# Ordering of the residual and ELU tail on the vector engine in the pipelined GNN and GAT kernel, drain trips included

A Trainium2 kernel in raw Bass, reviewed for correctness before it was run.

## The reference

~~~python
import numpy as np
import jax
import jax.numpy as jnp
def _softmax(x, axis=-1):
    return jax.nn.softmax(x, axis=axis)
def _gelu(x):
    return jax.nn.gelu(x, approximate=True)
def _silu(x):
    return jax.nn.silu(x)
def _sigmoid(x):
    return jax.nn.sigmoid(x)
def _layernorm(x, axis=-1, eps=1e-05):
    m = jnp.mean(x, axis=axis, keepdims=True)
    v = jnp.var(x, axis=axis, keepdims=True)
    return (x - m) / jnp.sqrt(v + eps)
def _scatter_add(tgt, idx, src, axis=0):
    return tgt.at[idx].add(src)
def _segment_sum(src, seg, n):
    return jax.ops.segment_sum(src, seg, n)
kernel_name = 'mk_adj_resnorm_d2_adj_r2_d4aa5c'
def setup_inputs(seed: int=0):
    np.random.seed(seed)
    _w = jnp.asarray
    def _rec_inputs():
        import jax
        import jax.numpy as jnp
        _gk = jax.random.key(seed)
        x = -0.0002928 + 1 * jax.random.normal(jax.random.fold_in(_gk, 1), (16, 512, 128), jnp.float32)
        _a = jax.random.bernoulli(jax.random.fold_in(_gk, 2), 0.015625, (16, 512, 512))
        adj = _a.astype(jnp.int32)
        return (x, adj)
    x, adj = _rec_inputs()
    def _L0_gnn_setup():
        import jax, jax.numpy as jnp
        import numpy as np
        OUT = 128
        NUM_LAYERS = 3
        def _gru_cell(inp, h, w_ih, w_hh, b_ih, b_hh):
            gi = inp @ w_ih.T + b_ih
            gh = h @ w_hh.T + b_hh
            i_r, i_z, i_n = jnp.split(gi, 3, axis=-1)
            h_r, h_z, h_n = jnp.split(gh, 3, axis=-1)
            r = jax.nn.sigmoid(i_r + h_r)
            z = jax.nn.sigmoid(i_z + h_z)
            n = jnp.tanh(i_n + r * h_n)
            return (1.0 - z) * n + z * h
        key = jax.random.key(seed)
        ks = jax.random.split(key, 8)
        B, N, D = (32, 256, 128)
        x = jax.random.normal(ks[0], (B, N, D), dtype=jnp.float32)
        adj = jax.random.randint(ks[1], (B, N, N), 0, 2, dtype=jnp.int32)
        s = 1.0 / np.sqrt(OUT)
        weight = jax.random.uniform(ks[2], (NUM_LAYERS, OUT, OUT), jnp.float32, -s, s)
        w_ih = jax.random.uniform(ks[3], (3 * OUT, OUT), jnp.float32, -s, s)
        w_hh = jax.random.uniform(ks[4], (3 * OUT, OUT), jnp.float32, -s, s)
        b_ih = jax.random.uniform(ks[5], (3 * OUT,), jnp.float32, -s, s)
        b_hh = jax.random.uniform(ks[6], (3 * OUT,), jnp.float32, -s, s)
        return {'x': x, 'adj': adj, 'weight': weight, 'w_ih': w_ih, 'w_hh': w_hh, 'b_ih': b_ih, 'b_hh': b_hh}
    _L0_gnn_all = _L0_gnn_setup()
    _L0_gnn_in = {k: v for k, v in _L0_gnn_all.items() if k in ('weight', 'w_ih', 'w_hh', 'b_ih', 'b_hh')}
    del _L0_gnn_all
    def _L1_gnn_setup():
        import jax, jax.numpy as jnp
        import numpy as np
        B, N, F_IN, F_OUT = (8, 1024, 128, 128)
        ALPHA = 0.2
        NEG_BIG = -9000000000000000.0
        key = jax.random.key(seed)
        k1, k2, k3, k4 = jax.random.split(key, 4)
        x = jax.random.normal(k1, (B, N, F_IN), dtype=jnp.float32)
        adj = jax.random.randint(k2, (B, N, N), 0, 2, dtype=jnp.int32)
        gain = 1.414
        lim_W = gain * np.sqrt(6.0 / (F_IN + F_OUT))
        W = jax.random.uniform(k3, (F_IN, F_OUT), dtype=jnp.float32, minval=-lim_W, maxval=lim_W)
        lim_a = gain * np.sqrt(6.0 / (2 * F_OUT + 1))
        a = jax.random.uniform(k4, (2 * F_OUT, 1), dtype=jnp.float32, minval=-lim_a, maxval=lim_a)
        return {'x': x, 'adj': adj, 'W': W, 'a': a}
    _L1_gnn_all = _L1_gnn_setup()
    _L1_gnn_in = {k: v for k, v in _L1_gnn_all.items() if k in ('W', 'a')}
    del _L1_gnn_all
    return {'x': x, 'adj': adj, 'L0_gnn_weight': _L0_gnn_in['weight'], 'L0_gnn_w_ih': _L0_gnn_in['w_ih'], 'L0_gnn_w_hh': _L0_gnn_in['w_hh'], 'L0_gnn_b_ih': _L0_gnn_in['b_ih'], 'L0_gnn_b_hh': _L0_gnn_in['b_hh'], 'L1_gnn_W': _L1_gnn_in['W'], 'L1_gnn_a': _L1_gnn_in['a']}
def reference(x, adj, L0_gnn_weight, L0_gnn_w_ih, L0_gnn_w_hh, L0_gnn_b_ih, L0_gnn_b_hh, L1_gnn_W, L1_gnn_a):
    import jax
    import jax.numpy as jnp
    def _L0_gnn_ref(x, adj, weight, w_ih, w_hh, b_ih, b_hh):
        import jax, jax.numpy as jnp
        import numpy as np
        OUT = 128
        NUM_LAYERS = 3
        def _gru_cell(inp, h, w_ih, w_hh, b_ih, b_hh):
            gi = inp @ w_ih.T + b_ih
            gh = h @ w_hh.T + b_hh
            i_r, i_z, i_n = jnp.split(gi, 3, axis=-1)
            h_r, h_z, h_n = jnp.split(gh, 3, axis=-1)
            r = jax.nn.sigmoid(i_r + h_r)
            z = jax.nn.sigmoid(i_z + h_z)
            n = jnp.tanh(i_n + r * h_n)
            return (1.0 - z) * n + z * h
        A = (adj != 0).astype(x.dtype)
        h = x
        L = weight.shape[0]
        for i in range(L):
            m = jnp.einsum('bnd,de->bne', h, weight[i])
            aggr = jnp.einsum('bst,bsd->btd', A, m)
            h = _gru_cell(aggr, h, w_ih, w_hh, b_ih, b_hh)
        return h
    def _L1_gnn_ref(x, adj, W, a):
        import jax, jax.numpy as jnp
        import numpy as np
        B, N, F_IN, F_OUT = (8, 1024, 128, 128)
        ALPHA = 0.2
        NEG_BIG = -9000000000000000.0
        h = jnp.einsum('bnf,fo->bno', x, W)
        a1 = a[:F_OUT, 0]
        a2 = a[F_OUT:, 0]
        s1 = h @ a1
        s2 = h @ a2
        e = jax.nn.leaky_relu(s1[:, :, None] + s2[:, None, :], negative_slope=ALPHA)
        att = jnp.where(adj > 0, e, jnp.float32(NEG_BIG))
        att = jax.nn.softmax(att, axis=1)
        h_prime = jnp.einsum('bij,bjo->bio', att, h)
        return jax.nn.elu(h_prime)
    x = _layernorm(x + _L0_gnn_ref(x, adj, L0_gnn_weight, L0_gnn_w_ih, L0_gnn_w_hh, L0_gnn_b_ih, L0_gnn_b_hh), axis=-1)
    x = _layernorm(x + _L1_gnn_ref(x, adj, L1_gnn_W, L1_gnn_a), axis=-1)
    return x
_drawn_inputs = setup_inputs
def setup_inputs(seed=0):
    import zlib
    import numpy as np
    out = dict(_drawn_inputs(seed))
    spreads = {}
    factors = {}
    for name, (base, spread) in spreads.items():
        noise = np.random.default_rng([zlib.crc32(name.encode()), seed]).standard_normal(out[name].shape)
        drawn = base * np.exp(spread * noise) if base else spread * noise
        out[name] = jnp.asarray(drawn.astype(out[name].dtype))
    for name, factor in factors.items():
        out[name] = (out[name] * factor).astype(out[name].dtype)
    return out
~~~

## The kernel before

This version failed with a data race:

~~~text
RaceCondition: Single-core race (core 0)
READ(res) without proper synchronization with prior op WRITE(res) which is DVE instruction #1213, but this READ is only synchronized with DVE instructions through #1212.
Prior Instruction I-2532 : DVE TensorScalarPtr wait:S[q_made]>=16 out=[dt.float32@res_set:[[512, 128], [1, 512]]] in=[dt.float32@p_in_set:[[512, 128], [1, 512]], 0, dt.float32@x1_set:[[512, 128], [1, 512]]] op0=AluOpType.max reverse0=False op1=AluOpType.add reverse1=False apply_transpose=False is_tensor_scalar_addr=False is_scalar_tensor_tensor=True is_tensor_tensor_scan=False negate_second_output=False  update:S[res_made]++1
Current Instruction I-2534 : DVE TensorScalarPtr wait:S[elu_exp]>=16 out=[dt.float32@y2_set:[[512, 128], [1, 512]]] in=[dt.float32@elu_e_set:[[512, 128], [1, 512]], -1, dt.float32@res_set:[[512, 128], [1, 512]]] op0=AluOpType.add reverse0=False op1=AluOpType.add reverse1=False apply_transpose=False is_tensor_scalar_addr=False is_scalar_tensor_tensor=True is_tensor_tensor_scan=False negate_second_output=False  update:S[y2_made]++1
~~~

~~~python
from contextlib import ExitStack
import concourse.bass as bass
from concourse import mybir
def gnn_gat_kernel(nc, x, adj, weight, w_ih, w_hh, b_ih, b_hh, gat_w, gat_a, out):
    f32, f32r, bf16, i32 = mybir.dt.float32, mybir.dt.float32r, mybir.dt.bfloat16, mybir.dt.int32
    ALU, ACT = mybir.AluOpType, mybir.ActivationFunctionType
    B, N, D = x.shape
    P = 128
    NT = N // P
    LAYERS = weight.shape[0]
    GATES = 3
    RING = 5
    LAG = LAYERS
    BIG = float(2 ** 53)
    ALPHA = 0.2
    EPS = 1e-5
    def is_int(t):
        return not isinstance(t, bass.RuntimeValue)
    def has_layer(t, k):
        return not is_int(t) or 0 <= t - k < B
    def has_gat(t):
        return not is_int(t) or 0 <= t - LAG < B
    def had_gat(t):
        return not is_int(t) or has_gat(t - 1)
    def has_nat(t, k):
        return not is_int(t) or 1 <= t <= B
    def slot(t, k):
        q = LAYERS * t - LAYERS + (LAYERS - 1 - k)
        if is_int(t):
            q += (1 if t == 0 else 0) - (1 if t == B + 1 else 0)
        return q
    def turn(t, k):
        return 2 * t - 2 + k
    def split_count(t, k):
        return 2 * t + (1 - k)
    x_t = x.rearrange("b (s p) d -> b p s d", p=P)
    adj_t = adj.rearrange("b (s p) n -> b p s n", p=P)
    out_t = out.rearrange("b (s p) d -> b p s d", p=P)
    ctx = ExitStack()
    with ctx:
        def sb(name, shape, dt=f32):
            return ctx.enter_context(nc.sbuf_tensor(name, shape, dt))
        def sem(name):
            return ctx.enter_context(nc.semaphore(name))
        ident = sb("ident", [P, P])
        ident_r = sb("ident_r", [P, P], f32r)
        mask_eye = sb("mask_eye", [P, P], bf16)
        w_nat = sb("w_nat", [P, LAYERS, D])
        wih_nat = sb("wih_nat", [P, GATES, D])
        whh_nat = sb("whh_nat", [P, GATES, D])
        rows = sb("rows", [8, P])
        cols = sb("cols", [P, 8])
        w_T = sb("w_T", [P, LAYERS, D])
        wih_T = sb("wih_T", [P, GATES * D])
        gatw = sb("gatw", [P, D])
        gatw_T = sb("gatw_T", [P, D])
        a_wide = sb("a_wide", [P, 2, P])
        whh_hi = sb("whh_hi", [P, GATES * D], f32r)
        whh_lo = sb("whh_lo", [P, GATES * D], f32r)
        wc_hi = sb("wc_hi", [P, LAYERS, GATES * D], f32r)
        wc_lo = sb("wc_lo", [P, LAYERS, GATES * D], f32r)
        wa1_hi = sb("wa1_hi", [P, P], f32r)
        wa1_lo = sb("wa1_lo", [P, P], f32r)
        wa2x4 = sb("wa2x4", [P, D])
        half_b = sb("half_b", [P, GATES])
        tick = sb("tick", [P, 8])
        eps = sb("eps", [P, NT])
        minus_half = sb("minus_half", [P, NT])
        x_nat = sb("x_nat", [P, NT, D])
        x_res = sb("x_res", [P, NT, D])
        adj_in = sb("adj_in", [P, NT, N], i32)
        edge = sb("edge", [P, RING, NT, N], f32r)
        off = sb("off", [P, RING, NT, N], bf16)
        hT = sb("hT", [P, LAYERS + 1, N])
        hT_hi = sb("hT_hi", [P, LAYERS, N], f32r)
        hT_lo = sb("hT_lo", [P, LAYERS, N], f32r)
        h_nat = sb("h_nat", [P, LAYERS, 2, NT * D], f32r)
        agg_hi = sb("agg_hi", [P, N], f32r)
        agg_lo = sb("agg_lo", [P, N], f32r)
        hn = sb("hn", [P, N])
        tr = sb("tr", [P, N])
        tz = sb("tz", [P, N])
        t1 = sb("t1", [P, N])
        t2 = sb("t2", [P, N])
        nn = sb("nn", [P, N])
        dd = sb("dd", [P, N])
        ee = sb("ee", [P, N])
        y1 = sb("y1", [P, NT, D])
        y2 = sb("y2", [P, NT, D])
        stats = sb("stats", [P, 2, NT, 6])
        mv = sb("mv", [P, 2, NT, 2])
        var_eps = sb("var_eps", [P, 2, NT])
        rstd = sb("rstd", [P, 2, NT])
        x1 = sb("x1", [P, NT, D])
        x1T_hi = sb("x1T_hi", [P, N], f32r)
        x1T_lo = sb("x1T_lo", [P, N], f32r)
        s2_junk = sb("s2_junk", [P, NT, D])
        s2x4 = sb("s2x4", [P, NT])
        relu4 = sb("relu4", [P, 2, N])
        neg_e = sb("neg_e", [P, 2, N])
        neg_max = sb("neg_max", [P, NT])
        prob = sb("prob", [P, NT, N])
        col_sum = sb("col_sum", [P, NT])
        inv_sum = sb("inv_sum", [P, NT])
        x1_div = sb("x1_div", [P, NT, D])
        yT = sb("yT", [P, N])
        elu_q = sb("elu_q", [P, NT * D])
        elu_e = sb("elu_e", [P, NT * D])
        res = sb("res", [P, NT * D])
        out_nat = sb("out_nat", [P, NT, D])
        def bank(name, n=512, dt=f32):
            return ctx.enter_context(nc.psum_tensor(name, [P, n], dt))
        p_agg = bank("p_agg")
        p_hn = bank("p_hn")
        p_r = bank("p_r")
        p_z = bank("p_z")
        p_in = bank("p_in")
        p_turn = bank("p_turn", 2 * N, f32r)
        p_gat = bank("p_gat")
        p_xT = p_turn[:, 0:N].bitcast(f32)
        p_odd = p_turn[:, N:2 * N].bitcast(f32)
        p_score = [p_gat[:, :], p_odd]
        const_in = sem("const_in")
        made_ident = sem("made_ident")
        made_const = sem("made_const")
        const_turned = sem("const_turned")
        const_kept = sem("const_kept")
        const_mul = sem("const_mul")
        const_hi = sem("const_hi")
        const_lo = sem("const_lo")
        x_in = sem("x_in")
        x_res_in = sem("x_res_in")
        adj_loaded = sem("adj_loaded")
        edge_made = sem("edge_made")
        off_made = sem("off_made")
        x_hi_made = sem("x_hi_made")
        x_lo_made = sem("x_lo_made")
        xT_turned = sem("xT_turned")
        xT_kept = sem("xT_kept")
        xT_hi_made = sem("xT_hi_made")
        xT_lo_made = sem("xT_lo_made")
        agg_done = sem("agg_done")
        agg_hi_made = sem("agg_hi_made")
        agg_lo_made = sem("agg_lo_made")
        hn_done = sem("hn_done")
        hn_kept = sem("hn_kept")
        r_done = sem("r_done")
        in_done = sem("in_done")
        z_done = sem("z_done")
        r_tanh = sem("r_tanh")
        z_tanh = sem("z_tanh")
        t1_made = sem("t1_made")
        t2_made = sem("t2_made")
        n_tanh = sem("n_tanh")
        d_made = sem("d_made")
        e_made = sem("e_made")
        h_made = sem("h_made")
        h_hi_made = sem("h_hi_made")
        h_lo_made = sem("h_lo_made")
        nat_turned = sem("nat_turned")
        nat_kept = sem("nat_kept")
        h3_turned = sem("h3_turned")
        y1_made = sem("y1_made")
        y2_made = sem("y2_made")
        stats_made = [sem(f"stats_made{n}") for n in range(2)]
        var_made = [sem(f"var_made{n}") for n in range(2)]
        eps_added = [sem(f"eps_added{n}") for n in range(2)]
        rstd_made = [sem(f"rstd_made{n}") for n in range(2)]
        x1_made = sem("x1_made")
        x1T_turned = sem("x1T_turned")
        x1T_hi_made = sem("x1T_hi_made")
        x1T_lo_made = sem("x1T_lo_made")
        s2_made = sem("s2_made")
        score_done = sem("score_done")
        relu_done = sem("relu_done")
        nege_made = sem("nege_made")
        exp_done = sem("exp_done")
        inv_made = sem("inv_made")
        div_made = sem("div_made")
        att_done = sem("att_done")
        yT_kept = sem("yT_kept")
        gat_done = sem("gat_done")
        q_made = sem("q_made")
        elu_exp = sem("elu_exp")
        res_made = sem("res_made")
        out_made = sem("out_made")
        stored = sem("stored")
        block = ctx.enter_context(nc.Block())
        def run(eng, iteration):
            for t in range(LAG + 1):
                iteration(t)
            with eng.Fori(LAG + 1, B) as t:
                iteration(t)
            for t in range(B, B + LAG + 1):
                iteration(t)
        @block.sync
        def _(sp):
            def load_adj(b):
                sp.dma_start(adj_in[:, :, :], adj_t[b]).then_inc(adj_loaded, 16)
            sp.dma_start(x_nat[:, :, :], x_t[0]).then_inc(x_in, 16)
            load_adj(0)
            loads = [(w_nat[:, :, :], weight.rearrange("l d e -> d l e")),
                     (wih_nat[:, :, :], w_ih.rearrange("(g p) e -> p g e", p=P)),
                     (whh_nat[:, :, :], w_hh.rearrange("(g p) e -> p g e", p=P)),
                     (rows[0:3, :], b_ih.rearrange("(g p) -> g p", p=P)),
                     (rows[3:6, :], b_hh.rearrange("(g p) -> g p", p=P)),
                     (rows[6:8, :], gat_a.rearrange("(g p) o -> g (p o)", p=P)),
                     (gatw[:, :], gat_w)]
            for dst, src in loads:
                sp.dma_start(dst, src).then_inc(const_in, 16)
            def store(b):
                sp.wait_ge(out_made, b + 1)
                sp.dma_start(out_t[b], out_nat[:, :, :]).then_inc(stored, 16)
            def iteration(t):
                if has_layer(t + 1, 0):
                    sp.wait_ge(xT_turned, t + 1)
                    sp.wait_ge(x_lo_made, t + 1)
                    sp.dma_start(x_nat[:, :, :], x_t[t + 1]).then_inc(x_in, 16)
                    sp.wait_ge(edge_made, t + 1)
                    sp.wait_ge(off_made, t + 1)
                    load_adj(t + 1)
                if has_gat(t + 1):
                    if not is_int(t) or t - LAG >= 0:
                        sp.wait_ge(y1_made, t - LAG + 1)
                    sp.dma_start(x_res[:, :, :], x_t[t + 1 - LAG]).then_inc(x_res_in, 16)
                if not is_int(t) or t - LAG >= 1:
                    store(t - LAG - 1)
            for t in range(LAG + 1):
                iteration(t)
            with sp.Fori(LAG + 1, B - 1) as t:
                iteration(t)
            for t in range(B - 1, B + LAG):
                iteration(t)
            store(B - 1)
            sp.wait_ge(stored, 16 * B)
        @block.gpsimd
        def _(pool):
            nc.gpsimd.memset(ident[:, :], 0.0).then_inc(made_ident, 1)
            nc.gpsimd.memset(mask_eye[:, :], 0.0).then_inc(made_ident, 1)
            pool.wait_ge(made_ident, 2)
            for m, v in ((ident, 1.0), (mask_eye, -BIG)):
                nc.gpsimd.affine_select(out=m[:, :], in_=m[:, :], compare_op=ALU.not_equal, fill=v, base=0,
                                        pattern=[[-1, P]], channel_multiplier=1).then_inc(made_ident, 1)
            nc.gpsimd.memset(minus_half[:, :], -0.5).then_inc(made_ident, 1)
            nc.gpsimd.memset(eps[:, :], EPS).then_inc(made_ident, 1)
            pool.wait_ge(made_ident, 6)
            def root(which, count):
                nc.gpsimd.tensor_tensor(var_eps[:, which, :], mv[:, which, :, 1], eps[:, :], ALU.add)\
                    .then_inc(eps_added[which], 1)
                pool.wait_ge(eps_added[which], count)
                return nc.gpsimd.tensor_tensor(rstd[:, which, :], var_eps[:, which, :], minus_half[:, :], ALU.pow)
            def iteration(t):
                b = t - LAG
                if has_gat(t):
                    pool.wait_ge(var_made[0], b + 1)
                    root(0, b + 1).then_inc(rstd_made[0], 1)
                if had_gat(t):
                    pool.wait_ge(var_made[1], b)
                    root(1, b).then_inc(rstd_made[1], 1)
            iteration(LAG)
            with pool.Fori(LAG + 1, B + LAG) as t:
                iteration(t)
            iteration(B + LAG)
        @block.tensor
        def _(pe):
            def split_product(dst, w_hi, w_lo, r_hi, r_lo, start, stop):
                nc.tensor.matmul(dst, w_lo, r_hi, start=start, stop=False)
                nc.tensor.matmul(dst, w_hi, r_lo, start=False, stop=False)
                return nc.tensor.matmul(dst, w_hi, r_hi, start=False, stop=stop)
            pe.wait_ge(made_ident, 5)
            pe.wait_ge(const_in, 16 * 7)
            for k in range(LAYERS):
                nc.tensor.transpose(p_agg[:, k * P:(k + 1) * P], w_nat[:, k, :], ident[:, :])
            nc.tensor.transpose(p_agg[:, 3 * P:4 * P], gatw[:, :], ident[:, :]).then_inc(const_turned, 1)
            for g in range(GATES):
                nc.tensor.transpose(p_hn[:, g * P:(g + 1) * P], wih_nat[:, g, :], ident[:, :])
            nc.tensor.transpose(p_hn[:, 3 * P:3 * P + 8], rows[:, :], ident[0:8, 0:8]).then_inc(const_turned, 1)
            for g in range(GATES):
                last = nc.tensor.transpose(p_r[:, g * P:(g + 1) * P], whh_nat[:, g, :], ident[:, :])
            last.then_inc(const_turned, 1)
            pe.wait_ge(const_kept, 6)
            for k, dst in enumerate((p_z, p_in, p_gat)):
                nc.tensor.matmul(dst[:, 0:GATES * D], w_T[:, k, :], wih_T[:, :], start=True, stop=True)\
                    .then_inc(const_mul, 1)
            nc.tensor.matmul(p_xT[:, 0:P], gatw_T[:, :], a_wide[:, 0, :], start=True, stop=True)\
                .then_inc(const_mul, 1)
            nc.tensor.matmul(p_odd[:, 0:D], a_wide[:, 1, :], gatw_T[:, :], start=True, stop=True)\
                .then_inc(const_mul, 1)
            pe.wait_ge(const_hi, 6)
            pe.wait_ge(const_lo, 5)
            def layer(t, k, between=None):
                q, b = slot(t, k), t - k
                later = not (is_int(t) and q == 0)
                if k == 0:
                    pe.wait_ge(x_hi_made, b + 1)
                    pe.wait_ge(x_lo_made, b + 1)
                    pe.wait_ge(edge_made, b + 1)
                else:
                    pe.wait_ge(nat_kept, turn(t if k == 1 else t - 1, k - 1) + 1)
                if later:
                    pe.wait_ge(agg_lo_made, q)
                for s in range(NT):
                    for part in (1, 0):
                        last = nc.tensor.matmul(p_agg[:, :], h_nat[:, k, part, s * D:(s + 1) * D],
                                                edge[:, b % RING, s, :],
                                                start=(s == 0 and part == 1), stop=(s == NT - 1 and part == 0))
                last.then_inc(agg_done, 1)
                if k == 0:
                    pe.wait_ge(xT_hi_made, b + 1)
                    pe.wait_ge(xT_lo_made, b + 1)
                h = (hT_hi[:, k, :], hT_lo[:, k, :])
                def w(hi, lo, g):
                    return hi[:, g * D:(g + 1) * D], lo[:, g * D:(g + 1) * D]
                if later:
                    pe.wait_ge(hn_kept, q)
                split_product(p_hn[:, :], *w(whh_hi, whh_lo, 2), *h, True, True).then_inc(hn_done, 1)
                if later:
                    pe.wait_ge(r_tanh, q)
                split_product(p_r[:, :], *w(whh_hi, whh_lo, 0), *h, True, False)
                if later:
                    pe.wait_ge(z_tanh, q)
                split_product(p_z[:, :], *w(whh_hi, whh_lo, 1), *h, True, False)
                if between:
                    between()
                pe.wait_ge(agg_hi_made, q + 1)
                pe.wait_ge(agg_lo_made, q + 1)
                a = (agg_hi[:, :], agg_lo[:, :])
                wc = (wc_hi[:, k, :], wc_lo[:, k, :])
                split_product(p_r[:, :], *w(*wc, 0), *a, False, True).then_inc(r_done, 1)
                if later:
                    pe.wait_ge(t2_made, q)
                if k == LAYERS - 1 and had_gat(t):
                    pe.wait_ge(res_made, t - LAG)
                split_product(p_in[:, :], *w(*wc, 2), *a, True, True).then_inc(in_done, 1)
                split_product(p_z[:, :], *w(*wc, 1), *a, False, True).then_inc(z_done, 1)
            def to_nat(t, k):
                src = t - 1 if k == 0 else t
                pe.wait_ge(h_hi_made, split_count(src, k))
                pe.wait_ge(h_lo_made, split_count(src, k))
                if k == 0:
                    if not is_int(t) or t >= 2:
                        pe.wait_ge(nat_kept, turn(t - 1, 1) + 1)
                    else:
                        pe.wait_ge(xT_lo_made, t)
                else:
                    if has_layer(t, 0):
                        pe.wait_ge(xT_lo_made, t + 1)
                    pe.wait_ge(nat_kept, turn(t, 0) + 1)
                    if has_gat(t):
                        pe.wait_ge(nege_made, NT * (t - LAG) + NT)
                for part, src_T in ((0, hT_hi), (1, hT_lo)):
                    for s in range(NT):
                        last = nc.tensor.transpose(p_turn[:, part * N + s * P:part * N + (s + 1) * P],
                                                   src_T[:, k + 1, s * P:(s + 1) * P], ident_r[:, :])
                last.then_inc(nat_turned, 1)
            def scores(t, tiles):
                b = t - LAG
                if tiles[0] == 0:
                    pe.wait_ge(x1T_hi_made, b + 1)
                    pe.wait_ge(x1T_lo_made, b + 1)
                    if has_nat(t, 0):
                        pe.wait_ge(nat_kept, turn(t, 0) + 1)
                for j in tiles:
                    if j >= 2:
                        pe.wait_ge(nege_made, NT * b + j - 1)
                    dst = p_score[j % 2]
                    split_product(dst, wa1_hi[:, :], wa1_lo[:, :], x1T_hi[:, :], x1T_lo[:, :], True, False)
                    for s in range(NT):
                        last = nc.tensor.matmul(dst[:, s * P:(s + 1) * P],
                                                off[:, b % RING, s, j * P:(j + 1) * P], mask_eye[:, :],
                                                start=False, stop=(s == NT - 1))
                    last.then_inc(score_done, 1)
            def iteration(t):
                b = t - LAG
                if has_gat(t):
                    pe.wait_ge(h_made, slot(t - 1, 2) + 1)
                    if not is_int(t) or b > 0:
                        pe.wait_ge(yT_kept, b)
                    for s in range(NT):
                        last = nc.tensor.transpose(p_gat[:, s * P:(s + 1) * P], hT[:, LAYERS, s * P:(s + 1) * P],
                                                   ident[:, :])
                    last.then_inc(h3_turned, 1)
                if has_layer(t, 2):
                    layer(t, 2, (lambda: to_nat(t, 0)) if has_nat(t, 0) else None)
                elif has_nat(t, 0):
                    to_nat(t, 0)
                if has_gat(t):
                    pe.wait_ge(x1_made, b + 1)
                    for s in range(NT):
                        last = nc.tensor.transpose(p_gat[:, s * P:(s + 1) * P], x1[:, s, :], ident[:, :])
                    last.then_inc(x1T_turned, 1)
                if has_layer(t, 1):
                    layer(t, 1, (lambda: scores(t, (0, 1))) if has_gat(t) else None)
                elif has_gat(t):
                    scores(t, (0, 1))
                if has_layer(t, 0):
                    pe.wait_ge(x_in, 16 * (t + 1))
                    if has_nat(t, 0):
                        pe.wait_ge(nat_kept, turn(t, 0) + 1)
                    for s in range(NT):
                        last = nc.tensor.transpose(p_xT[:, s * P:(s + 1) * P], x_nat[:, s, :], ident[:, :])
                    last.then_inc(xT_turned, 1)
                if has_gat(t):
                    scores(t, (2, 3))
                if has_layer(t, 0):
                    layer(t, 0)
                if has_gat(t):
                    pe.wait_ge(div_made, b + 1)
                    pe.wait_ge(exp_done, NT * b + NT)
                    for j in range(NT):
                        last = nc.tensor.matmul(p_gat[:, :], x1_div[:, j, :], prob[:, j, :],
                                                start=(j == 0), stop=(j == NT - 1))
                    last.then_inc(att_done, 1)
                if has_nat(t, 1):
                    to_nat(t, 1)
                if has_gat(t):
                    pe.wait_ge(yT_kept, b + 1)
                    if has_layer(t, 0):
                        pe.wait_ge(t2_made, slot(t, 0) + 1)
                    for s in range(NT):
                        last = nc.tensor.matmul(p_in[:, s * D:(s + 1) * D], yT[:, s * P:(s + 1) * P], gatw[:, :],
                                                start=True, stop=True)
                    last.then_inc(gat_done, 1)
            run(pe, iteration)
        @block.scalar
        def _(act):
            act.wait_ge(const_turned, 1)
            nc.scalar.activation(w_T[:, :, :], p_agg[:, 0:3 * P].rearrange("p (l d) -> p l d", l=LAYERS),
                                 ACT.Identity).then_inc(const_kept, 1)
            nc.scalar.activation(gatw_T[:, :], p_agg[:, 3 * P:4 * P], ACT.Identity).then_inc(const_kept, 1)
            act.wait_ge(const_turned, 2)
            nc.scalar.activation(wih_T[:, :], p_hn[:, 0:GATES * D], ACT.Identity).then_inc(const_kept, 1)
            nc.scalar.activation(cols[:, :], p_hn[:, 3 * P:3 * P + 8], ACT.Identity).then_inc(const_kept, 1)
            act.wait_ge(const_turned, 3)
            nc.scalar.activation(whh_hi[:, :], p_r[:, 0:GATES * D], ACT.Identity).then_inc(const_hi, 1)
            for k, src in enumerate((p_z, p_in, p_gat)):
                act.wait_ge(const_mul, k + 1)
                nc.scalar.activation(wc_hi[:, k, :], src[:, 0:GATES * D], ACT.Identity).then_inc(const_hi, 1)
            act.wait_ge(const_mul, 4)
            nc.scalar.activation(wa1_hi[:, :], p_xT[:, 0:P], ACT.Identity).then_inc(const_hi, 1)
            act.wait_ge(const_mul, 5)
            nc.scalar.activation(wa2x4[:, :], p_odd[:, 0:D], ACT.Identity, scale=4.0).then_inc(const_hi, 1)
            act.wait_ge(made_const, 3)
            act.wait_ge(const_kept, 6)
            def agg_part(t, k):
                act.wait_ge(agg_done, slot(t, k) + 1)
                nc.scalar.activation(agg_hi[:, :], p_agg[:, :], ACT.Identity).then_inc(agg_hi_made, 1)
            def gate_hn(t, k):
                q = slot(t, k)
                act.wait_ge(hn_done, q + 1)
                if not (is_int(t) and q == 0):
                    act.wait_ge(t1_made, q)
                nc.scalar.activation(hn[:, :], p_hn[:, :], ACT.Identity, bias=half_b[:, 2:3], scale=0.5)\
                    .then_inc(hn_kept, 1)
            def gate_r(t, k):
                act.wait_ge(r_done, slot(t, k) + 1)
                nc.scalar.activation(tr[:, :], p_r[:, :], ACT.Tanh, bias=half_b[:, 0:1], scale=0.5)\
                    .then_inc(r_tanh, 1)
            def gate_z(t, k):
                q = slot(t, k)
                act.wait_ge(z_done, q + 1)
                if not (is_int(t) and q == 0):
                    act.wait_ge(e_made, q)
                nc.scalar.activation(tz[:, :], p_z[:, :], ACT.Tanh, bias=half_b[:, 1:2], scale=0.5)\
                    .then_inc(z_tanh, 1)
            def gate_n(t, k):
                q = slot(t, k)
                act.wait_ge(t2_made, q + 1)
                if not (is_int(t) and q == 0):
                    act.wait_ge(h_made, q)
                nc.scalar.activation(nn[:, :], t2[:, :], ACT.Tanh, bias=cols[:, 2:3]).then_inc(n_tanh, 1)
            def split_h(t, k):
                act.wait_ge(h_made, slot(t, k) + 1)
                nc.scalar.activation(hT_hi[:, k + 1, :], hT[:, k + 1, :], ACT.Identity).then_inc(h_hi_made, 1)
            def keep_nat(t, k):
                act.wait_ge(nat_turned, turn(t, k) + 1)
                nc.scalar.activation(h_nat[:, k + 1, :, :],
                                     p_turn[:, :].bitcast(f32).rearrange("p (h n) -> p h n", h=2), ACT.Identity)\
                    .then_inc(nat_kept, 1)
            def relu_tile(b, j):
                act.wait_ge(score_done, NT * b + j + 1)
                if j >= 2:
                    act.wait_ge(nege_made, NT * b + j - 1)
                nc.scalar.activation(relu4[:, j % 2, :], p_score[j % 2], ACT.Relu,
                                     bias=s2x4[:, j:j + 1], scale=4.0).then_inc(relu_done, 1)
            def exp_tile(b, j):
                act.wait_ge(nege_made, NT * b + j + 1)
                nc.scalar.activation(prob[:, j, :], neg_e[:, j % 2, :], ACT.Exp, bias=neg_max[:, j:j + 1],
                                     scale=-1.0, accum_out=col_sum[:, j:j + 1]).then_inc(exp_done, 1)
            def elu(b):
                act.wait_ge(gat_done, b + 1)
                nc.scalar.activation(elu_q[:, :], p_in[:, :], ACT.Relu, scale=-1.0).then_inc(q_made, 1)
                act.wait_ge(q_made, b + 1)
                nc.scalar.activation(elu_e[:, :], elu_q[:, :], ACT.Exp, scale=-1.0).then_inc(elu_exp, 1)
            def iteration(t):
                b = t - LAG
                if had_gat(t):
                    elu(b - 1)
                if has_layer(t, 2):
                    agg_part(t, 2)
                    gate_hn(t, 2)
                    gate_r(t, 2)
                if has_nat(t, 0):
                    keep_nat(t, 0)
                if has_layer(t, 2):
                    gate_z(t, 2)
                if has_gat(t):
                    act.wait_ge(x1T_turned, b + 1)
                    nc.scalar.activation(x1T_hi[:, :], p_gat[:, :], ACT.Identity).then_inc(x1T_hi_made, 1)
                if has_layer(t, 2):
                    gate_n(t, 2)
                if has_layer(t, 1):
                    agg_part(t, 1)
                    gate_hn(t, 1)
                if has_layer(t, 0):
                    act.wait_ge(x_in, 16 * (t + 1))
                    if not is_int(t) or t >= 1:
                        act.wait_ge(agg_done, slot(t - 1, 0) + 1)
                    nc.scalar.activation(h_nat[:, 0, 0, :].rearrange("p (s d) -> p s d", s=NT), x_nat[:, :, :],
                                         ACT.Identity).then_inc(x_hi_made, 1)
                if has_gat(t):
                    act.wait_ge(s2_made, b + 1)
                    relu_tile(b, 0)
                    relu_tile(b, 1)
                if has_layer(t, 1):
                    gate_r(t, 1)
                if has_gat(t):
                    exp_tile(b, 0)
                if has_layer(t, 1):
                    gate_z(t, 1)
                if has_gat(t):
                    exp_tile(b, 1)
                if has_layer(t, 1):
                    gate_n(t, 1)
                if has_layer(t, 0):
                    act.wait_ge(xT_turned, t + 1)
                    if not is_int(t) or t >= 1:
                        act.wait_ge(d_made, slot(t - 1, 0) + 1)
                    nc.scalar.activation(hT_hi[:, 0, :], p_xT, ACT.Identity).then_inc(xT_hi_made, 1)
                if has_gat(t):
                    relu_tile(b, 2)
                if has_layer(t, 0):
                    act.wait_ge(xT_lo_made, t + 1)
                    nc.scalar.activation(hT[:, 0, :], p_xT, ACT.Identity).then_inc(xT_kept, 1)
                if has_gat(t):
                    relu_tile(b, 3)
                    exp_tile(b, 2)
                if has_layer(t, 1):
                    split_h(t, 1)
                if has_gat(t):
                    exp_tile(b, 3)
                if has_layer(t, 0):
                    agg_part(t, 0)
                    gate_hn(t, 0)
                    gate_r(t, 0)
                    gate_z(t, 0)
                    gate_n(t, 0)
                    split_h(t, 0)
                if has_gat(t):
                    act.wait_ge(att_done, b + 1)
                    nc.scalar.activation(yT[:, :], p_gat[:, :], ACT.Identity).then_inc(yT_kept, 1)
                if has_nat(t, 1):
                    keep_nat(t, 1)
            run(act, iteration)
        @block.vector
        def _(dve):
            dve.wait_ge(made_ident, 5)
            nc.vector.tensor_copy(ident_r[:, :], ident[:, :]).then_inc(made_const, 1)
            dve.wait_ge(const_kept, 4)
            for g in range(2):
                nc.vector.tensor_copy(a_wide[:, g, :], cols[:, 6 + g:7 + g].broadcast_to([P, P]))\
                    .then_inc(const_kept, 1)
            nc.vector.tensor_tensor(t1[:, 0:2], cols[:, 0:2], cols[:, 3:5], ALU.add).then_inc(made_const, 1)
            nc.vector.tensor_scalar(half_b[:, 2:3], cols[:, 5:6], 0.5, None, ALU.mult)
            dve.wait_ge(made_const, 2)
            nc.vector.tensor_scalar(half_b[:, 0:2], t1[:, 0:2], 0.5, None, ALU.mult).then_inc(made_const, 1)
            dve.wait_ge(const_hi, 1)
            nc.vector.tensor_tensor(whh_lo[:, :], p_r[:, 0:GATES * D], whh_hi[:, :].bitcast(f32), ALU.subtract)\
                .then_inc(const_lo, 1)
            for k, src in enumerate((p_z, p_in, p_gat)):
                dve.wait_ge(const_hi, k + 2)
                nc.vector.tensor_tensor(wc_lo[:, k, :], src[:, 0:GATES * D], wc_hi[:, k, :].bitcast(f32),
                                        ALU.subtract).then_inc(const_lo, 1)
            dve.wait_ge(const_hi, 5)
            nc.vector.tensor_tensor(wa1_lo[:, :], p_xT[:, 0:P], wa1_hi[:, :].bitcast(f32), ALU.subtract)\
                .then_inc(const_lo, 1)
            dve.wait_ge(const_hi, 6)
            def agg_part(t, k):
                q = slot(t, k)
                dve.wait_ge(agg_hi_made, q + 1)
                nc.vector.tensor_tensor(agg_lo[:, :], p_agg[:, :], agg_hi[:, :].bitcast(f32), ALU.subtract)\
                    .then_inc(agg_lo_made, 1)
            def make_t1(t, k):
                q = slot(t, k)
                dve.wait_ge(hn_kept, q + 1)
                dve.wait_ge(r_tanh, q + 1)
                nc.vector.scalar_tensor_tensor(t1[:, :], tr[:, :], 1.0, hn[:, :], ALU.add, ALU.mult)\
                    .then_inc(t1_made, 1)
            def make_t2(t, k):
                q = slot(t, k)
                dve.wait_ge(t1_made, q + 1)
                dve.wait_ge(in_done, q + 1)
                if not (is_int(t) and q == 0):
                    dve.wait_ge(n_tanh, q)
                nc.vector.tensor_tensor(t2[:, :], p_in[:, :], t1[:, :], ALU.add).then_inc(t2_made, 1)
            def make_d(t, k):
                q = slot(t, k)
                dve.wait_ge(n_tanh, q + 1)
                if k == 0:
                    dve.wait_ge(xT_kept, t + 1)
                nc.vector.tensor_tensor(dd[:, :], hT[:, k, :], nn[:, :], ALU.subtract).then_inc(d_made, 1)
            def make_e(t, k):
                q = slot(t, k)
                dve.wait_ge(d_made, q + 1)
                dve.wait_ge(z_tanh, q + 1)
                nc.vector.scalar_tensor_tensor(ee[:, :], tz[:, :], 1.0, dd[:, :], ALU.add, ALU.mult)\
                    .then_inc(e_made, 1)
            def make_h(t, k):
                q = slot(t, k)
                dve.wait_ge(e_made, q + 1)
                nc.vector.scalar_tensor_tensor(hT[:, k + 1, :], ee[:, :], 0.5, nn[:, :], ALU.mult, ALU.add)\
                    .then_inc(h_made, 1)
            def split_h(t, k):
                dve.wait_ge(h_hi_made, split_count(t, k))
                nc.vector.tensor_tensor(hT_lo[:, k + 1, :], hT[:, k + 1, :], hT_hi[:, k + 1, :].bitcast(f32),
                                        ALU.subtract).then_inc(h_lo_made, 1)
            def after_wait(n):
                nc.vector.memset(tick[:, n:n + 1], 0.0)
            def node_stats(which, src):
                for s in range(NT):
                    last = nc.vector.bn_stats(stats[:, which, s, :], src[:, s, :])
                last.then_inc(stats_made[which], 1)
            def moments(which, b):
                dve.wait_ge(stats_made[which], b + 1)
                after_wait(which)
                for s in range(NT):
                    last = nc.vector.bn_aggr(mv[:, which, s, :], stats[:, which, s, :])
                last.then_inc(var_made[which], 1)
            def normalize(which, dst, src):
                for s in range(NT):
                    last = nc.vector.tensor_scalar(dst[:, s, :], src[:, s, :], mv[:, which, s, 0:1],
                                                   rstd[:, which, s:s + 1], ALU.subtract, ALU.mult)
                return last
            def neg_e_tile(b, j):
                dve.wait_ge(relu_done, NT * b + j + 1)
                if j >= 2:
                    dve.wait_ge(exp_done, NT * b + j - 1)
                after_wait(2 + j)
                nc.vector.tensor_tensor_reduce(neg_e[:, j % 2, :], p_score[j % 2], relu4[:, j % 2, :],
                                               -ALPHA, 3e38, ALU.add, ALU.min, neg_max[:, j:j + 1])\
                    .then_inc(nege_made, 1)
            def iteration(t):
                b = t - LAG
                if has_gat(t):
                    dve.wait_ge(h3_turned, b + 1)
                    dve.wait_ge(x_res_in, 16 * (b + 1))
                    nc.vector.tensor_tensor(y1[:, :, :], p_gat[:, :].rearrange("p (s d) -> p s d", s=NT),
                                            x_res[:, :, :], ALU.add).then_inc(y1_made, 1)
                if had_gat(t):
                    dve.wait_ge(q_made, b)
                    nc.vector.scalar_tensor_tensor(res[:, :], p_in[:, :], 0.0,
                                                   x1[:, :, :].rearrange("p s d -> p (s d)"),
                                                   ALU.max, ALU.add).then_inc(res_made, 1)
                if has_gat(t):
                    dve.wait_ge(y1_made, b + 1)
                    node_stats(0, y1)
                if has_layer(t, 2):
                    agg_part(t, 2)
                if has_gat(t):
                    moments(0, b)
                if has_layer(t, 0):
                    dve.wait_ge(adj_loaded, 16 * (t + 1))
                    nc.vector.tensor_scalar(edge[:, t % RING, :, :], adj_in[:, :, :], 0.0, None, ALU.not_equal)\
                        .then_inc(edge_made, 1)
                if has_gat(t):
                    dve.wait_ge(rstd_made[0], b + 1)
                    if had_gat(t):
                        dve.wait_ge(res_made, b)
                    normalize(0, x1, y1).then_inc(x1_made, 1)
                if has_layer(t, 2):
                    make_t1(t, 2)
                if had_gat(t):
                    dve.wait_ge(elu_exp, b)
                    nc.vector.scalar_tensor_tensor(y2[:, :, :].rearrange("p s d -> p (s d)"), elu_e[:, :], -1.0,
                                                   res[:, :], ALU.add, ALU.add).then_inc(y2_made, 1)
                if has_layer(t, 2):
                    make_t2(t, 2)
                if has_gat(t):
                    dve.wait_ge(x1_made, b + 1)
                    for s in range(NT):
                        last = nc.vector.tensor_tensor_reduce(s2_junk[:, s, :], x1[:, s, :], wa2x4[:, :], 1.0, 0.0,
                                                              ALU.mult, ALU.add, s2x4[:, s:s + 1])
                    last.then_inc(s2_made, 1)
                if had_gat(t):
                    dve.wait_ge(y2_made, b)
                    node_stats(1, y2)
                if has_gat(t):
                    dve.wait_ge(x1T_hi_made, b + 1)
                    nc.vector.tensor_tensor(x1T_lo[:, :], p_gat[:, :], x1T_hi[:, :].bitcast(f32), ALU.subtract)\
                        .then_inc(x1T_lo_made, 1)
                if has_layer(t, 2):
                    make_d(t, 2)
                if has_layer(t, 1):
                    agg_part(t, 1)
                if has_layer(t, 2):
                    make_e(t, 2)
                if had_gat(t):
                    moments(1, b - 1)
                if has_layer(t, 2):
                    make_h(t, 2)
                if has_layer(t, 0):
                    dve.wait_ge(x_hi_made, t + 1)
                    nc.vector.tensor_tensor(h_nat[:, 0, 1, :].rearrange("p (s d) -> p s d", s=NT), x_nat[:, :, :],
                                            h_nat[:, 0, 0, :].bitcast(f32).rearrange("p (s d) -> p s d", s=NT),
                                            ALU.subtract).then_inc(x_lo_made, 1)
                if has_gat(t):
                    neg_e_tile(b, 0)
                if has_layer(t, 1):
                    make_t1(t, 1)
                if has_gat(t):
                    neg_e_tile(b, 1)
                if has_layer(t, 1):
                    make_t2(t, 1)
                if had_gat(t):
                    dve.wait_ge(rstd_made[1], b)
                    if not is_int(b) or b >= 2:
                        dve.wait_ge(stored, 16 * (b - 1))
                    normalize(1, out_nat, y2).then_inc(out_made, 1)
                if has_layer(t, 0):
                    dve.wait_ge(xT_hi_made, t + 1)
                    nc.vector.tensor_tensor(hT_lo[:, 0, :], p_xT, hT_hi[:, 0, :].bitcast(f32), ALU.subtract)\
                        .then_inc(xT_lo_made, 1)
                if has_layer(t, 1):
                    make_d(t, 1)
                if has_gat(t):
                    neg_e_tile(b, 2)
                if has_layer(t, 1):
                    make_e(t, 1)
                if has_gat(t):
                    neg_e_tile(b, 3)
                if has_layer(t, 1):
                    make_h(t, 1)
                if has_layer(t, 0):
                    nc.vector.tensor_scalar(off[:, t % RING, :, :], adj_in[:, :, :], 0.0, None, ALU.is_le)\
                        .then_inc(off_made, 1)
                if has_layer(t, 1):
                    split_h(t, 1)
                if has_layer(t, 0):
                    agg_part(t, 0)
                if has_gat(t):
                    dve.wait_ge(exp_done, NT * b + NT)
                    nc.vector.reciprocal(inv_sum[:, :], col_sum[:, :]).then_inc(inv_made, 1)
                    dve.wait_ge(inv_made, b + 1)
                    nc.vector.tensor_tensor(x1_div[:, :, :], x1[:, :, :],
                                            inv_sum[:, :].rearrange("p (s o) -> p s o", o=1).broadcast_to([P, NT, D]),
                                            ALU.mult).then_inc(div_made, 1)
                if has_layer(t, 0):
                    make_t1(t, 0)
                    make_t2(t, 0)
                    make_d(t, 0)
                    make_e(t, 0)
                    make_h(t, 0)
                    split_h(t, 0)
            run(dve, iteration)
_INS = ["x", "adj", "L0_gnn_weight", "L0_gnn_w_ih", "L0_gnn_w_hh", "L0_gnn_b_ih", "L0_gnn_b_hh", "L1_gnn_W",
        "L1_gnn_a"]
def kernel(**inputs):
    import numpy as _np
    import concourse.bacc as _bacc
    from concourse import mybir as _mybir
    from concourse.bass_utils import run_bass_kernel_spmd as _run
    nc = _bacc.Bacc("TRN2", target_bir_lowering=False, num_devices=1)
    arrays, args = {}, []
    for name in _INS:
        a = _np.ascontiguousarray(inputs[name])
        arrays[f"in_{name}"] = a
        args.append(nc.dram_tensor(f"in_{name}", a.shape, _mybir.dt.from_np(a.dtype), kind="ExternalInput").ap())
    shape = arrays["in_x"].shape
    args.append(nc.dram_tensor("out_0", shape, _mybir.dt.float32, kind="ExternalOutput").ap())
    gnn_gat_kernel(nc, *args)
    r = _run(nc, [arrays], core_ids=[0])
    return r.results[0]["out_0"]
~~~

## The change

The kernel pipelines 16 graphs through three GRU message-passing layers, a layer norm, a graph-attention block with ELU, and a second layer norm, with explicit semaphores between five engines. The revision makes the instruction that forms `y2` from `elu_e` and `res` wait for the completion of the instruction that writes `res`. Every trip, including the last drain trip where no graph is in the attention stage, should then order that read after the write on the vector engine.

~~~diff
--- before.py
+++ after.py
@@ -680,8 +680,9 @@
                 if has_layer(t, 2):
                     make_t1(t, 2)
                 if had_gat(t):
                     dve.wait_ge(elu_exp, b)
+                    dve.wait_ge(res_made, b)
                     nc.vector.scalar_tensor_tensor(y2[:, :, :].rearrange("p s d -> p (s d)"), elu_e[:, :], -1.0,
                                                    res[:, :], ALU.add, ALU.add).then_inc(y2_made, 1)
                 if has_layer(t, 2):
                     make_t2(t, 2)
~~~

## The check

The check is the build for the chip, then a run in the instruction-level simulator with its race detector on. The run must end, and the outputs must be finite and agree with the reference within bounds. The ways it can end:

A. it passes
B. a data race: two accesses to the same memory (SBUF, PSUM or DRAM) that nothing orders, a PSUM bank conflict among them
C. a semaphore race: a wait that different increments can meet, or an increment or clear that is not ordered with a wait and can change what the wait sees
D. deadlock or hang: instructions wait on each other for ever, whether the build finds the cycle, the simulator stops, or the run times out
E. NaN or inf turns up in an output or on the way
F. wrong values: finite, but they differ from the reference by more than the check allows
G. a read of memory that was never written or still holds another tile's data, or an access out of bounds
H. the build refuses the kernel: no space, an operand or instruction that the hardware rules do not allow, or a check of the builder such as low-precision accumulation
I. the chip stops the program with an error

## The review, before the run

**The changed place.** `res` is written by one DVE instruction (`.then_inc(res_made, 1)`) and read by the next `had_gat` step. In trips t = 4..18 `has_gat(t)` also holds, so `dve.wait_ge(res_made, b)` before `normalize(0, ...)` already covered the read. At t = 19, b = 16 and `has_gat` is false. That wait disappears, which matches the reported `q_made>=16` and `elu_exp>=16`. The new wait sits directly before the read.

**Counts.** `res_made` rises once per `had_gat` trip, t = 4..19, so after trip t it equals t − 3 = b. The increment precedes the wait in the same queue and depends only on `q_made`, so no cycle arises. There is one incrementer and no clear, so no semaphore race. In the Fori, `b` is the expression already used in such waits.

**Rest of trip t = 19.** The earlier run stopped here, so the code after the failing read is the least proven.
- `y2` is overwritten. Its last readers are `node_stats(1)` and `normalize(1)` of t = 18, both before the reciprocal whose `inv_made` DVE awaits.
- `elu_e` is written by ACT after `gat_done` 16. PE reached that after `div_made` 16, which follows the t = 18 read of `elu_e`.
- `node_stats(1, y2)` waits for `y2_made` 16. `moments(1, 15)` waits for `stats_made[1]` 16.
- `mv[:, 1]` was read at t = 18 by Pool and DVE. DVE awaited `rstd_made[1]` 15, and its own reads precede `inv_made`.
- Pool runs `iteration(B + LAG)`: `var_made[1]` 16, then `eps_added[1]` 16 (one increment per trip, 16 trips), then the pow. Overwriting `rstd[:, 1]` is safe because `var_made[1]` 16 completes after the t = 18 normalize.
- `normalize(1)` waits for `rstd_made[1]` 16, which through Pool also covers `mv`. It waits for `stored` 16·15 = 240, exactly stores 0..14.
- `store(15)` waits for `out_made` 16. The final wait is 256 = 16·16. SP issues stores 0..14 at t = 4..18 and one after, 16 in all.
- PSUM: DVE reads `p_in` only after `q_made`, so ACT's Relu read has finished. Only the second Exp runs beside it, on SBUF. PE has no work at t = 19.

**Earlier trips.** The simulator reached the last trip with the detector on. The extra wait only adds order. `slot` runs 0..47 without gaps, including the corrections at t = 0 and t = 17.

**Values.**
- GRU: `wc` = W·w_ihᵀ is applied to Aᵀh. The gates use 0.5·(1+tanh(x/2)), with `half_b` halved to match. `h` = n + 0.5·(tz+1)·(h−n) matches the reference.
- Attention: partitions are j and the free axis is i. `neg_e` = −0.2·(s1 + 4·relu(s1+s2)) drops 0.2·s2[j], which is constant along the softmax axis.
- Masked entries become −2^53, which bf16 holds exactly, and exp gives 0. A fully masked column (about 3e-4 per column, so a few are expected) has equal entries, exp(0) = 1 and a uniform 1/512, as in the reference. The sum is never 0, so there is no inf.
- ELU: exp(−relu(−h)) − 1 + max(h, 0) + x1 is right. `x1` is overwritten only after `res_made`.
- Hi/lo f32r splits keep near-fp32 products. Both norms use population variance and eps 1e-5.

**Build and reads.** No new buffer, shape or dtype. All operands of the tail are written before they are read.

The least trusted place is the tail of t = 19, after `y2`, because the detector has never checked it. Each access there has a wait. Numerical agreement is also unproven by an earlier finished run, though the algebra closes.

Chances: A 0.89, B 0.05, C 0.005, D 0.01, E 0.005, F 0.03, G 0.004, H 0.003, I 0.003.

Forecast: A.

## The result

The version passed the check.

## Why

**The changed read.** The two runs differ by one line, `dve.wait_ge(res_made, b)` before the instruction that forms `y2`. Without it the detector stopped on this read; with it the check passes. The message fixes the trip: `elu_exp>=16` is the wait with b = 16, so t = 19.

In trips t = 4..18 both `had_gat` and `has_gat` hold, and an older `dve.wait_ge(res_made, b)` stands before `normalize(0, x1, y1)`. That wait was there to protect `x1`, but it also ordered `res`. At t = 19 `has_gat` is false, so it disappears. The layer work disappears too, which leaves the write and the read of `res` next to each other on DVE.

The Trainium skill, page "VectorE: DVE Perf Modes", states that a read after a write on the same engine is not made safe by program order. A semaphore wait is one of the remedies it names.

**The number in the wait.** `res_made` rises once in each of t = 4..19, so it is t − 3 = b after the write. A wait for `b + 1` would hang at t = 4: DVE would want 2 when only 1 has been given, and the next increment lies behind it in the same queue (not run). The same wait placed under `has_gat(t)` would leave t = 19 as it was (not run).

**What already covered older accesses.** The message says the read was synchronized through #1212, and #1213 is the write of `res`. In code order the last DVE instruction of t = 18 makes `x1_div` and increments `div_made`. PE waits on `div_made`, then `att_done`, `yT_kept`, `gat_done` and `elu_exp` lead back to DVE. That chain fits "through #1212": every DVE access of t ≤ 18 was already ordered, and only the newest write was not.

**The rest of t = 19.** The earlier run had not checked this part.
- `node_stats(1, y2)` follows `dve.wait_ge(y2_made, b)` with 16.
- `moments(1, b - 1)` waits for `stats_made[1]` 16.
- Pool waits for `var_made[1]` 16, then for `eps_added[1]` 16 between its add and its pow.
- `normalize(1, out_nat, y2)` waits for `rstd_made[1]` 16 and `stored` 16·15 = 240.

Without the `stored` wait, `out_nat` could be overwritten during a store. With `16 * b` there, t = 4 would hang. DVE's wait stands before `normalize(1, ...)`, and SP's `store(0)` waits for `out_made` 1, which that normalize gives. So DVE would wait for a store that waits for DVE (not run).

**A similar conditional wait.** `if k == LAYERS - 1 and had_gat(t):` guards `pe.wait_ge(res_made, t - LAG)` before PE overwrites `p_in`. At t = 18 layer 2 is gone, and this wait with it. PE's GAT product into `p_in` is still held by `pe.wait_ge(div_made, b + 1)`, which comes after that trip's `res` on DVE. The earlier run had passed this point, because `elu_exp` reached 16.

**Values.** The pass shows finite outputs within bounds. The masked term −2^53 gives exp 0 in a column with an edge, and a uniform column where no edge exists. A column has no edge with probability (63/64)^512 ≈ 3.1e-4, about 2.6 of 8192 columns.

**Not settled.** The size of the numerical margin is not shown. Nor is it shown which of the other waits are needed, since none was removed.

## On a chip

The pass does not show how close the chip's Exp and Tanh come to the simulator's; the Trainium skill, page "ScalarE: Activation LUTs", gives exp errors of up to 165 ULP measured on trn2. How the chip rounds the `float32r` halves of the hi/lo splits, and how accurate `ALU.pow` is on GpSimd, rests on nothing shown.

## The review in hindsight

The forecast was right. The deciding step was to ask which wait had covered `res` in the other trips, and to find it in the `has_gat` branch: "At t = 19, b = 16 and `has_gat` is false. That wait disappears". That explains both why the detector passed t = 4..18 and why one line is enough for this read.

The second useful step was to take the code after the old stopping point as unchecked and to walk t = 19 to the final `stored` wait with numbers. The review left the phrase "through #1212" unused. Reading it as the `div_made` chain would have closed the older DVE accesses in one argument instead of buffer by buffer. It also did not spell out PE's conditional `res_made` wait at t = 18, relying instead on the earlier run having passed there, which holds.

## What to carry to other kernels

In a software pipeline with fill and drain trips, list for each access the wait that orders it and the condition that wait stands under. If the wait sits in another stage's branch, evaluate both conditions at the first and last trips; here the read ran without that wait only at t = 19. When a race report has stopped a run, count the code behind that point afresh, since the detector has not yet judged it. An in-order VectorE queue does not replace a semaphore between a write and a read that follows it directly.
